# A change to a kernel

A Trainium2 kernel in raw Bass. Each change is traced through the code before it is run; then its result is given, and at the end why.

## The inputs

From the reference program:

~~~python
kernel_name = 'mk_conv_preact_d2_conv_nhwc32_b144b7'
_drawn_inputs = setup_inputs
def setup_inputs(seed: int = 0):
    np.random.seed(seed)
    _w = jnp.asarray
    def _rec_inputs():
        import jax
        import jax.numpy as jnp
        _gk = jax.random.key(seed)
        x = -7.109e-05 + 0.9999 * jax.random.normal(jax.random.fold_in(_gk, 1), (8, 512, 512, 32), jnp.float32)
        return x
    x = _rec_inputs()
    def _L0_conv_setup():
        import jax, jax.numpy as jnp
        import numpy as np
        B, H, Wd, C = (8, 512, 512, 32)
        MODES = 32
        key = jax.random.key(seed)
        k1, k2 = jax.random.split(key)
        x = jax.random.normal(k1, (B, H, Wd, C), dtype=jnp.float32)
        scale = (2.0 / (C + C)) ** 0.5
        W = jax.random.normal(k2, (MODES, MODES, C, C), dtype=jnp.float32) * scale
        return {'x': x, 'W': W}
    _L0_conv_all = _L0_conv_setup()
    _L0_conv_in = {k: v for k, v in _L0_conv_all.items() if k in ('W', )}
    del _L0_conv_all
    def _L1_conv_setup():
        import jax, jax.numpy as jnp
        import numpy as np
        from jax import lax
        EPSILON = 1e-06
        def _sobel_kernels(channels, dtype):
            kx = np.array([[1, 0, -1], [2, 0, -2], [1, 0, -1]], np.float32) / 4.0
            ky = np.array([[1, 2, 1], [0, 0, 0], [-1, -2, -1]], np.float32) / 4.0
            kx = jnp.asarray(np.tile(kx[:, :, None, None], [1, 1, 1, channels]), dtype)
            ky = jnp.asarray(np.tile(ky[:, :, None, None], [1, 1, 1, channels]), dtype)
            return (kx, ky)
        def _avg_pool3_same(x):
            dims, strides = ((1, 3, 3, 1), (1, 1, 1, 1))
            sums = lax.reduce_window(x, jnp.array(0, x.dtype), lax.add, dims, strides, 'SAME')
            ones = jnp.ones((1, x.shape[1], x.shape[2], 1), x.dtype)
            counts = lax.reduce_window(ones, jnp.array(0, x.dtype), lax.add, dims, strides, 'SAME')
            return sums / counts
        def _depthwise3(x, kernel):
            c = x.shape[-1]
            return lax.conv_general_dilated(x, kernel, window_strides=(1, 1), padding='SAME', dimension_numbers=('NHWC', 'HWIO', 'NHWC'), feature_group_count=c)
        key = jax.random.key(seed)
        x = jax.random.normal(key, (8, 512, 512, 32), dtype=jnp.float32)
        return {'x': x}
    _L1_conv_all = _L1_conv_setup()
    _L1_conv_in = {k: v for k, v in _L1_conv_all.items() if k in ()}
    del _L1_conv_all
    return {
        "x": x,
        "L0_conv_W": _L0_conv_in["W"],
    }
def setup_inputs(seed=0):
    import zlib
    import numpy as np
    out = dict(_drawn_inputs(seed))
    spreads = {}
    factors = {}
    for name, (base, spread) in spreads.items():
        noise = np.random.default_rng([zlib.crc32(name.encode()), seed]).standard_normal(out[name].shape)
        drawn = base * np.exp(spread * noise) if base else spread * noise
        out[name] = jnp.asarray(drawn.astype(out[name].dtype))
    for name, factor in factors.items():
        out[name] = (out[name] * factor).astype(out[name].dtype)
    return out
~~~

## The kernel

This version passes the check below. Parts that the changes do not touch are left out, as marked.

~~~python
from contextlib import ExitStack
import numpy as np
import concourse.bass as bass
from concourse import mybir
F32 = mybir.dt.float32
F32R = mybir.dt.float32r
ALU = mybir.AluOpType
ACT = mybir.ActivationFunctionType
AX = mybir.AxisListType
B, H, W, C = 8, 512, 512, 32
N = 512
MODES = 32
GROUP = 2
GROUPS = C // GROUP
BG = B * GROUPS
P = 128
RI = 2 * MODES
EPS_GN = 1e-5
EPS_GRAD = 1e-6
CG = 2
CH = C // CG
HG = GROUPS // CG
PH = 4
ROWS = P // PH
UP = W // PH
UG = UP + 2
SPAN = UG * GROUP
RB = 2
VALID = ROWS - 4
BLOCKS = (H - 8) // VALID
TILES = BLOCKS // RB
STRIP = 8
STRIP0 = H - STRIP
TURNS = CG * B
STEPS = TILES * HG
XSLOTS = 3
SIDE = P // 2
CW = 64
CHUNKS = W // CW
HB = H // P
XRING = 4
STREAMS = 2
SUB = CW // STREAMS
WPARTS = W // STREAMS // P
ZRING = 4
def tables():
    k = np.arange(MODES)
    ang = 2 * np.pi * np.outer(np.arange(N), k) / N
    cos, sin = np.cos(ang), np.sin(ang)
    fh = np.concatenate([cos, -sin], 1).reshape(HB, P, RI).transpose(1, 0, 2)
    at = np.arange(W)
    column = PH * (at % UP) + at // UP
    fw = np.stack([np.concatenate([cos, -sin], 1), np.concatenate([sin, cos], 1)], 1)[column]
# ... lines 54 to 56 left out
    rows = np.concatenate([cos * alpha, sin * alpha], 1).T / N
# ... lines 58 to 61 left out
    ew[:, 0, UP + 1] = 0.5 * (rows[:, -1] + rows[:, -2])
    ew[:, 1, UP + 1] = -(1.5 * rows[:, -1] + 0.5 * rows[:, -2])
    ew = np.tile(ew.reshape(RI, PH * UG), (2, 1))
    both = np.tile(np.concatenate([cos, -sin], 1).T / N, (2, 1))
    eh = np.concatenate([both[:, VALID * i:VALID * i + ROWS] for i in range(BLOCKS)] + [both[:, STRIP0:]] * (ROWS // STRIP), 1)
    pool = sum(np.eye(H, k=d) for d in (-1, 0, 1))
    pool[0] *= 1.5
# ... lines 69 to 72 left out
    hm = np.zeros((P, 3, 2, 2, P))
# ... lines 74 to 97 left out
def spectral_gradient_kernel(nc, x, w_modes, tab, out, od, strip_y):
    ctx = ExitStack()
    with ctx:
        def sb(name, shape, dt=F32, at=ctx):
            return at.enter_context(nc.sbuf_tensor(name, shape, dt))
        def ps(name, shape, at):
            return at.enter_context(nc.psum_tensor(name, shape, F32))
        def sem(name):
            return ctx.enter_context(nc.semaphore(name))
# ... lines 107 to 109 left out
        hmat = sb("hmat", [P, 3, 2, 2, P], F32R)
# ... lines 111 to 116 left out
        spectra = ExitStack()
        with spectra:
# ... lines 119 to 123 left out
            owner = sb("owner_t", [P, RB, B], at=spectra)
            ws_t = sb("ws_t", [RI, 2, P], at=spectra)
            wt = sb("wt", [P, MODES // 4, MODES, C], at=spectra)
            xs = sb("xs", [RI, B, C, MODES], at=spectra)
            ag = sb("ag", [P, B, GROUPS, 2], at=spectra)
            forward_pass(nc, sb, ps, sem, x, w_modes, tab, fh_t, fw_t, ident, ones, onerow, owner, ws_t, wt, xs, ag, eps_t)
            modes_pass(nc, sb, ps, sem, od, tab, ident, ones, onerow, owner, ws_t, wt, xs, ag, ew_hi, ew_lo,
                       eh_t, hmat, ghost_t, mean1, gscale, strip_mean, strip_scale)
        gradient_pass(nc, sb, ps, sem, x, out, od, strip_y, ew_hi, ew_lo, eh_t, hmat, ghost_t, mean1,
                      gscale, strip_mean, strip_scale, eps_t)
def need(engine, semaphore, count):
    if not (isinstance(count, int) and count <= 0):
        engine.wait_ge(semaphore, count)
def alone(engine, passed):
    engine.sem_inc(passed, 1)
def rolled(engine, count, body):
    body(0)
    with engine.Fori(1, count) as i:
        body(i)
def forward_pass(nc, sb, ps, sem, x, w_modes, tab, fh_t, fw_t, ident, ones, onerow, owner, ws_t, wt, xs, ag, eps_t):
    with ExitStack() as fwd:
# ... lines 145 to 151 left out
        xps = ps("xps", [RI, C * MODES], fwd)
# ... lines 153 to 157 left out
        modes_done, modes_used = sem("modes_done"), sem("modes_used")
        half_merged, passed = sem("half_merged"), sem("forward_passed")
# ... lines 160 to 163 left out
        TP = 512 // P
        PARTS = WPARTS * CH // TP
        with nc.Block() as block:
            @block.sync
            def _(sp):
                for t, name in loads:
                    sp.dma_start(t[:], tab[name]).then_inc(tables_in, 16)
                def image(b):
                    for k in range(CG):
                        for i in range(CHUNKS):
                            need(sp, z_done, (b * CG + k) * CHUNKS + i + 1 - XRING)
                            need(sp, chunk_counted, (b * CG + k) * CHUNKS + i + 1 - XRING)
                            sp.dma_start(xa[:, i % XRING], x_v[k * B + b, :, :, i * CW * CH:(i + 1) * CW * CH]
                                         ).then_inc(loaded[i % XRING], 16)
                rolled(sp, B, image)
            @block.gpsimd
            def _(pool):
                nc.gpsimd.memset(eps_t[:], EPS_GRAD)
                for r in range(4):
                    for s in range(MODES // 4):
                        pool.dma_start(wt[r * C:(r + 1) * C, s], w_v[r, :, s]).then_inc(weights_in, 16)
                pool.wait_ge(weights_in, 16 * MODES)
            @block.tensor
            def _(pe):
                pe.wait_ge(tables_in, 16 * len(loads))
                def image(b):
                    for k in range(CG):
                        blk = b * CG + k
                        for j in range(CHUNKS):
                            chunk = blk * CHUNKS + j
                            pe.wait_ge(loaded[j % XRING], 16 * (blk * (CHUNKS // XRING) + j // XRING + 1))
                            need(pe, z_used, chunk - ZRING + 1)
                            alone(pe, passed)
                            for t in range(HB):
                                for h in range(STREAMS):
                                    last = nc.tensor.matmul(
                                        zps[j % ZRING][h * RI:(h + 1) * RI], fh_t[:, t],
                                        xa[:, j % XRING, t, h * 512:(h + 1) * 512],
                                        start=(t == 0), stop=(t == HB - 1))
                            last.then_inc(z_done, 1)
                        pe.wait_ge(z_used, (blk + 1) * CHUNKS)
                        for o in range(PARTS):
                            need(pe, t_used, blk * PARTS + o - 1)
                            alone(pe, passed)
                            for c in range(TP):
                                part, ch = (o * TP + c) // CH, (o * TP + c) % CH
                                last = nc.tensor.transpose(tps[o % 2][:, c * P:(c + 1) * P],
                                                           zs[:, k, part * P:(part + 1) * P, ch], ident[:])
                            last.then_inc(t_done, 1)
                        if k == 0:
                            need(pe, modes_used, b)
                        for part in range(WPARTS):
                            pe.wait_ge(t_used, blk * PARTS + (part + 1) * (PARTS // WPARTS))
                            for h in range(STREAMS):
                                for ri in range(2):
                                    first, final = (part, h, ri) == (0, 0, 0), (part, h, ri) == (WPARTS - 1, STREAMS - 1, 1)
                                    last = nc.tensor.matmul(
                                        xps[:, k * 512:(k + 1) * 512], fw_t[:, part, h, ri],
                                        zt[:, part * CH:(part + 1) * CH, h, ri * MODES:(ri + 1) * MODES],
                                        start=first, stop=final)
                        last.then_inc(modes_done, 1)
                rolled(pe, B, image)
            @block.scalar
            def _(act):
                def image(b):
                    for k in range(CG):
                        blk = b * CG + k
                        for j in range(CHUNKS):
                            act.wait_ge(z_done, blk * CHUNKS + j + 1)
                            need(act, modes_done, blk - 1)
                            nc.scalar.activation(zs[:, k, j * SUB:(j + 1) * SUB], zps[j % ZRING][:],
                                                 ACT.Copy).then_inc(z_used, 1)
                        for o in range(PARTS):
                            act.wait_ge(t_done, blk * PARTS + o + 1)
                            need(act, modes_done, blk)
                            nc.scalar.activation(zt[:, o * TP:(o + 1) * TP], tps[o % 2][:],
                                                 ACT.Copy).then_inc(t_used, 1)
                    act.wait_ge(modes_done, (b + 1) * CG)
                    alone(act, passed)
                    nc.scalar.activation(xs[:, b], xps[:], ACT.Copy).then_inc(modes_used, 1)
                rolled(act, B, image)
            @block.vector
            def _(dve):
                def image(b):
                    for k in range(CG):
                        blk = b * CG + k
                        for i in range(CHUNKS):
                            dve.wait_ge(loaded[i % XRING], 16 * (blk * (CHUNKS // XRING) + i // XRING + 1))
                            if i == 0:
                                need(dve, half_merged, blk - 1)
                            v = xa[:, i % XRING].rearrange("p t (w c) -> p t w c", c=CH)
                            for g in range(HG):
                                last = nc.vector.bn_stats(bn[:, k, g, i], v[:, :, :, GROUP * g:GROUP * (g + 1)])
                            last.then_inc(chunk_counted, 1)
                        dve.wait_ge(chunk_counted, (blk + 1) * CHUNKS)
                        alone(dve, passed)
                        for g in range(HG):
                            last = nc.vector.bn_aggr(merged[:, k, g], bn[:, k, g])
                        last.then_inc(half_merged, 1)
                        dve.wait_ge(half_merged, blk + 1)
                        nc.vector.tensor_copy(ag[:, b, k * HG:(k + 1) * HG], merged[:, k])
                rolled(dve, B, image)
def modes_pass(nc, sb, ps, sem, od, tab, ident, ones, onerow, owner, ws_t, wt, xs, ag, ew_hi, ew_lo,
               eh_t, hmat, ghost_t, mean1, gscale, strip_mean, strip_scale):
    with ExitStack() as mod:
        split = sb("split", [P, B, C, 2, MODES], F32R, at=mod)
        mx = sb("mx", [RI, B, 2, 4, C], at=mod)
        prod = sb("prod", [RI, 2, B, C, 4], at=mod)
        part_sum = sb("part_sum", [RI, 2, BG], at=mod)
        sxy = sb("sxy", [RI, 2, BG], at=mod)
        dc = sb("dc", [1, B, C], at=mod)
        dc_parts = sb("dc_parts", [1, 2, B, C], F32R, at=mod)
        r0c = sb("r0c", [RI, B, C], at=mod)
        sx = sb("sx", [RI, B, 4, C], at=mod)
        xt = sb("xt", [P, MODES, B, 4], at=mod)
        wst = sb("wst", [P, MODES, C], at=mod)
        os = sb("os", [P, B * 4, MODES], at=mod)
        m0 = sb("m0", [P, BG], at=mod)
        v0 = sb("v0", [P, BG], at=mod)
        v1 = sb("v1", [P, BG], at=mod)
# ... lines 284 to 286 left out
        tmp = sb("tmp", [P, BG], at=mod)
        my = sb("my", [1, BG], at=mod)
        ew_raw = sb("ew_raw", [P, PH * UG], at=mod)
        hm_raw = sb("hm_raw", [P, 3, 2, 2, P], at=mod)
        small = ps("small", [P, 512], mod)
        ops = ps("ops", [P, 4, 512], mod)
        ops_t = [ps(f"ops_t{i}", [RI, 512], mod) for i in range(2)]
        link, part_link = sem("dve_link"), sem("part_link")
        sums_in, sums = sem("sums_in"), sem("sums")
        roots_in, roots = sem("roots_in"), sem("roots")
        raw_in, tables_hi = sem("raw_in"), sem("tables_hi")
        sx_done, wst_done, xt_ps, xt_done = sem("sx_done"), sem("wst_done"), sem("xt_ps"), sem("xt_done")
        mixed, os_done = sem("mixed"), sem("os_done")
        back, back_used = sem("back"), sem("back_used")
        modes_hi, modes_lo, mx_used = sem("modes_hi"), sem("modes_lo"), sem("mx_used")
        patched, stored = sem("modes_patched"), sem("modes_stored")
        passed = sem("modes_passed")
        TB = 4
        PARTS = MODES // 4
        def parts(engine, part):
            part(0)
            with engine.Fori(1, PARTS - 1) as s:
                part(s)
            part(PARTS - 1, last=True)
        def of_part(t, s):
            return t.rearrange("r b c (a e) -> r b a c e", a=4)[:, :, :, :, s]
        with nc.Block() as block:
            @block.vector
            def _(dve):
                V = nc.vector
                count = [0]
                def then(ins):
                    count[0] += 1
                    ins.then_inc(link, 1)
                    dve.wait_ge(link, count[0])
                def inverse_root(out, var, step):
                    dve.wait_ge(roots, step)
                    then(V.reciprocal(inv[:], root[:]))
                    then(V.tensor_tensor(tmp[:], inv[:], inv[:], ALU.mult))
                    then(V.tensor_tensor(tmp[:], tmp[:], var[:], ALU.mult))
                    then(V.tensor_scalar(tmp[:], tmp[:], -0.5, 1.5, ALU.mult, ALU.add))
                    then(V.tensor_tensor(out[:], inv[:], tmp[:], ALU.mult))
                V.tensor_copy(wst[:], wt[:, 0]).then_inc(wst_done, 1)
                dve.wait_ge(sums, 1)
                then(V.tensor_copy(m0[:], small[:, 0:BG]))
                agv = ag[:].rearrange("p b g s -> p (b g) s")
                then(V.tensor_tensor(tmp[:], agv[:, :, 0], m0[:], ALU.subtract))
                then(V.tensor_tensor(tmp[:], tmp[:], tmp[:], ALU.mult))
                V.tensor_tensor(v1[:], tmp[:], agv[:, :, 1], ALU.add).then_inc(sums_in, 1)
                dve.wait_ge(sums, 2)
                V.tensor_scalar(v0[:], small[:, 0:BG], EPS_GN, None, ALU.add).then_inc(roots_in, 1)
                inverse_root(r0, v0, 1)
                x0 = xs[0:1].rearrange("r b (g s) p -> r (b g) s p", s=GROUP)[:, :, :, 0]
                V.scalar_tensor_tensor(x0, m0[0:1, :, None].to_broadcast([1, BG, GROUP]), -float(H * W), x0,
                                       ALU.mult, ALU.add)
                then(V.tensor_copy(r0c[:].rearrange("r b (g s) -> r (b g) s", s=GROUP),
                                   r0[0:RI, :, None].to_broadcast([RI, BG, GROUP])))
                def scaled(s):
                    V.tensor_tensor(sx[:], of_part(xs[:], s), r0c[:, :, None, :].to_broadcast([RI, B, 4, C]),
                                    ALU.mult).then_inc(sx_done, 1)
                scaled(0)
                dve.wait_ge(tables_hi, 1)
                V.tensor_tensor(ew_lo[:], ew_raw[:], ew_hi[:].bitcast(F32), ALU.subtract)
                def part(s, last=False):
                    if not last:
                        dve.wait_ge(xt_ps, s + 1)
                        scaled(s + 1)
                        dve.wait_ge(mixed, s + 1)
                        alone(dve, passed)
                        V.tensor_copy(wst[:], wt[:, s + 1]).then_inc(wst_done, 1)
                    for v in range(2):
                        dve.wait_ge(modes_hi, 2 * s + v + 1)
                        alone(dve, passed)
                        ins = V.tensor_tensor(of_part(split[RI:P, :, :, v], s), mx[:, :, v],
                                              of_part(split[0:RI, :, :, v], s).bitcast(F32), ALU.subtract)
                    ins.then_inc(modes_lo, 1)
                    def then_part(step, ins):
                        ins.then_inc(part_link, 1)
                        dve.wait_ge(part_link, s * 2 + step)
                    y = mx[:, :, 0]
                    V.tensor_tensor(prod[:, 0].rearrange("r b c a -> r b a c"), y, of_part(xs[:], s), ALU.mult)
                    then_part(1, V.tensor_tensor(prod[:, 1].rearrange("r b c a -> r b a c"), y, y, ALU.mult))
                    if isinstance(s, int) and s == 0:
                        V.tensor_copy(dc[:], mx[0:1, :, 0, 0, :])
                        for row in (0, MODES):
                            for i in range(2):
                                ins = V.memset(prod[row:row + 1, i, :, :, 0], 0.0)
                        then(ins)
                    sums_of = prod[:].rearrange("r i b (g s) a -> r (i b g) (s a)", s=GROUP)
                    dst = sxy if isinstance(s, int) and s == 0 else part_sum
                    then_part(2, V.tensor_reduce(dst[:].rearrange("r i g -> r (i g)"), sums_of, axis=AX.X, op=ALU.add))
                    if dst is part_sum:
                        V.tensor_tensor(sxy[:], sxy[:], part_sum[:], ALU.add).then_inc(mx_used, 1)
                    else:
                        dve.sem_inc(mx_used, 1)
                    dve.wait_ge(mx_used, s + 1)
                parts(dve, part)
                V.tensor_reduce(my[:], dc[:].rearrange("r b (g s) -> r (b g) s", s=GROUP), axis=AX.X, op=ALU.add
                                ).then_inc(sums_in, 1)
                dve.wait_ge(sums, 4)
                then(V.tensor_tensor(tmp[:], v0[:], small[:, 0:BG], ALU.add))
                V.tensor_scalar(v1[:], tmp[:], EPS_GN, None, ALU.max).then_inc(roots_in, 1)
                then(V.tensor_tensor(mean1[:], m0[:], ops[:, 0, 0:BG], ALU.add))
                dcv = dc[:].rearrange("r b (g s) -> r (b g) s", s=GROUP)
                then(V.scalar_tensor_tensor(dcv, mean1[0:1, :, None].to_broadcast([1, BG, GROUP]), -float(H * W), dcv,
                                            ALU.mult, ALU.add))
                then(V.tensor_copy(dc_parts[:, 0], dc[:]))
                V.tensor_tensor(dc_parts[:, 1], dc[:], dc_parts[:, 0].bitcast(F32), ALU.subtract).then_inc(patched, 1)
                inverse_root(r0, v1, 2)
                then(V.tensor_tensor(tmp[:], r0[:], r0[:], ALU.mult))
# ... lines 397 to 404 left out
            def _(act):
                A = nc.scalar
                act.wait_ge(roots_in, 1)
                A.activation(root[:], v0[:], ACT.Sqrt).then_inc(roots, 1)
                act.wait_ge(raw_in, 16 * 4)
                A.activation(ew_hi[:], ew_raw[:], ACT.Copy).then_inc(tables_hi, 1)
                A.activation(hmat[:], hm_raw[:], ACT.Copy)
                def transposed(s):
                    act.wait_ge(xt_ps, s + 1)
                    xp = small[:].rearrange("p (b r q) -> p r q b", b=B, r=2)
                    for v, (r, scale) in enumerate([(0, 1.0), (1, -1.0), (1, 1.0), (0, 1.0)]):
                        last = A.activation(xt[:, :, :, v], xp[:, r], ACT.Copy, scale=scale)
                    last.then_inc(xt_done, 1)
                transposed(0)
                def part(s, last=False):
                    act.wait_ge(mixed, s + 1)
                    need(act, back, s * TB)
                    A.activation(os[:].rearrange("p v (k q) -> p k q v", k=4),
                                 ops[:, :, 0:256].rearrange("p k (q v) -> p k q v", v=32), ACT.Copy).then_inc(os_done, 1)
                    if not last:
                        transposed(s + 1)
                    need(act, mx_used, s)
                    flat = mx[:].rearrange("r b v a d -> r (b v a d)")
                    for i in range(TB):
                        act.wait_ge(back, s * TB + i + 1)
                        A.activation(flat[:, i * 512:(i + 1) * 512], ops_t[i % 2][:], ACT.Copy).then_inc(back_used, 1)
                    act.wait_ge(back_used, (s + 1) * TB)
                    alone(act, passed)
                    for v in range(2):
                        A.activation(of_part(split[0:RI, :, :, v], s), mx[:, :, v], ACT.Copy).then_inc(modes_hi, 1)
                parts(act, part)
                act.wait_ge(roots_in, 2)
                A.activation(root[:], v1[:], ACT.Sqrt).then_inc(roots, 1)
            @block.tensor
            def _(pe):
                T = nc.tensor
                agv = ag[:].rearrange("p b g s -> p (b g) s")
                T.matmul(small[:, 0:BG], ones[:], agv[:, :, 0], start=True, stop=True).then_inc(sums, 1)
                pe.wait_ge(sums_in, 1)
                T.matmul(small[:, 0:BG], ones[:], v1[:], start=True, stop=True).then_inc(sums, 1)
                pe.wait_ge(roots_in, 1)
                def transposes(s):
                    pe.wait_ge(sx_done, s + 1)
                    need(pe, xt_done, s)
                    alone(pe, passed)
                    for b in range(B):
                        last = T.transpose(small[:, b * RI:(b + 1) * RI],
                                           sx[:, b].rearrange("r a c -> r (a c)"), ident[0:RI, 0:RI])
                    last.then_inc(xt_ps, 1)
                transposes(0)
                def part(s, last=False):
                    pe.wait_ge(xt_done, s + 1)
                    pe.wait_ge(wst_done, s + 1)
                    need(pe, os_done, s)
                    alone(pe, passed)
                    for turn in range(4):
                        for q in range(MODES // 4):
                            for a in range(4):
                                k = (turn + a) % 4
                                rows = slice(C * a, C * (a + 1))
                                ins = T.matmul(
                                    ops[rows, k, q * 32:(q + 1) * 32], wst[rows, k * (MODES // 4) + q],
                                    xt[rows, k * (MODES // 4) + q].rearrange("c b v -> c (b v)"),
                                    start=True, stop=True)
                    ins.then_inc(mixed, 1)
                    if not last:
                        transposes(s + 1)
                    pe.wait_ge(os_done, s + 1)
                    for i in range(TB):
                        need(pe, back_used, s * TB + i - 1)
                        alone(pe, passed)
                        for k in range(4):
                            b, v = 2 * i + k // 2, k % 2
                            ins = T.transpose(
                                ops_t[i % 2][:, k * P:(k + 1) * P],
                                os[:, 4 * b + 2 * v:4 * b + 2 * v + 2].rearrange("p r q -> p (r q)"), ident[:])
                        ins.then_inc(back, 1)
                parts(pe, part)
                pe.wait_ge(sums_in, 2)
                T.matmul(small[:, 0:BG], ws_t[:, 0], sxy[:, 0], start=True, stop=False)
                T.matmul(small[:, 0:BG], ws_t[:, 1], sxy[:, 1], start=False, stop=True).then_inc(sums, 1)
                T.matmul(ops[:, 0, 0:BG], onerow[:], my[:], start=True, stop=True).then_inc(sums, 1)
            @block.sync
            def _(sp):
                for t, name in ((eh_t, "eh"), (ew_raw, "ew"), (hm_raw, "hm"), (ghost_t, "ghost")):
                    sp.dma_start(t[:], tab[name]).then_inc(raw_in, 16)
                sp.wait_ge(modes_lo, PARTS)
                for b in range(B):
                    sp.dma_start(od[b], split[:, b].rearrange("r d v p -> r (d v p)").bitcast(F32)).then_inc(stored, 16)
                sp.wait_ge(stored, 16 * B)
                sp.wait_ge(patched, 1)
                modes = od.rearrange("b r (c v p) -> r b c v p", v=2, c=C)
                for part in range(2):
                    sp.dma_start(modes[part * RI:part * RI + 1, :, :, 0, 0], dc_parts[:, part].bitcast(F32),
                                 allow_slow_non_contiguous=True).then_inc(stored, 16)
                sp.wait_ge(stored, 16 * (B + 2))
def gradient_pass(nc, sb, ps, sem, x, out, od, strip_y, ew_hi, ew_lo, eh_t, hmat, ghost_t, mean1,
                  gscale, strip_mean, strip_scale, eps_t):
    LAG_HI, LAG_LO, LAG_FIRST, LAG_SECOND, LAG_SQ, LAG_SUM, LAG_MAG, LAG_OUT = 1, 1, 2, 3, 3, 4, 5, 5
    PARTS = 3
    STAGES = 2
    HALF_G = 2 * UG
    with ExitStack() as gr:
# ... lines 508 to 532 left out
        passed = sem("gradient_passed")
        def turns(engine, turn):
            turn(0, 0)
            with engine.Fori(0, (TURNS - 2) // 2) as i:
# ... lines 537 to 558 left out
        def tail(lag):
            return [Step(TURNS, 0, CG, j, lag) for j in range(lag)]
# ... lines 561 to 571 left out
        def g_channel(parity, c):
            return g_t[:, parity, c // GROUP, :, :, c % GROUP]
        def g_columns(rows, parity, g, e):
            return g_t[rows, parity, g].rearrange("p h v c -> p (h v c)")[:, e * SPAN:(e + 1) * SPAN]
        def x_of(s, columns=slice(0, UG)):
            return xb[:, s.slot, :, columns, s.channels]
        def wide(t):
            return t.rearrange("p r (u c) -> p r u c", c=GROUP)
# ... lines 580 to 587 left out
        with nc.Block() as block:
            @block.sync
            def _(sp):
                def load(n, k, columns=range(PH)):
                    for e in columns:
                        for r in range(RB):
# ... lines 594 to 614 left out
                def store(n, k, e):
# ... lines 616 to 618 left out
                    if k == 0:
                        sp.dma_start(out[n, 0:2, e, :].rearrange("h (u c) -> h u c", c=CH),
                                     xb[e * ROWS:e * ROWS + 2, slot, 0, 1:1 + UP, :]).then_inc(x_out[e], 16)
                    sp.dma_start(dst, xb[first:first + VALID, slot, :, 1:1 + UP, :]).then_inc(x_out[e], 16)
                def turn(n, last=False):
                    for k in range(TILES):
                        sp.wait_ge(out_done, n * STEPS + (k + 1) * HG)
# ... lines 626 to 650 left out
                for cg in range(CG):
                    sp.wait_ge(out_done, TURNS * STEPS + (cg + 1) * HG)
                    for b in range(B):
                        for e in range(PH):
                            rows, r = of_strip(b, e, 2)
                            sp.dma_start(out[cg * B + b, STRIP0 + 2:, e, :].rearrange("h (u c) -> h u c", c=CH),
                                         xb[rows, cg, r, 1:1 + UP, :]).then_inc(x_out[e], 16)
                for e in range(PH):
                    sp.wait_ge(x_out[e], stores(TURNS - 1, TILES - 1) + 16 * B * CG)
            @block.gpsimd
            def _(pool):
                for slot in range(XSLOTS):
                    for column in (0, UG - 1):
                        nc.gpsimd.memset(xb[:, slot, :, column, :], 0.0).then_inc(cleared, 1)
                for two in range(2):
                    nc.gpsimd.memset(mag[:, two, 0, UP * GROUP:], 0.0).then_inc(cleared, 1)
                def fetch(m, c):
                    src = od[m % B].rearrange("(t r) (d v) -> r t d v", t=2, d=C)[:, :, bass.ds(m // B % CG * CH + c, 1), :]
                    for half in range(2):
                        pool.dma_start(raw[half * SIDE:(half + 1) * SIDE, c % STAGES],
                                       src.rearrange("r t d v -> r (t d) v")).then_inc(staged[c % STAGES], 16)
                def twice(n, c):
                    pool.wait_ge(staged[c % STAGES], 2 * 16 * (n * (CH // STAGES) + c // STAGES + 1))
                    pool.wait_ge(g_ps, 2 * ((n + 1) * CH + c + 1 - STAGES))
                    alone(pool, passed)
                    nc.gpsimd.tensor_copy(stage[:, c % STAGES],
                                          raw[:, c % STAGES, :, None, :].to_broadcast([P, 2, 2, 2 * MODES])).then_inc(doubled, 1)
                    pool.wait_ge(doubled, n * CH + c + 1)
                    alone(pool, passed)
                for c in range(STAGES):
                    fetch(1, c)
                def put_aside(n, pair):
                    pool.wait_ge(strip_copied, n * (HG // 2) + pair + 1)
                    for e in range(PH):
                        pool.dma_start(strip_y[n // (ROWS // STRIP), e, n % (ROWS // STRIP), :, 2 * pair:2 * pair + 2],
                                       aside[e * ROWS:e * ROWS + STRIP, 2 * pair:2 * pair + 2]).then_inc(strip_out, 16)
                def turn(n, parity):
                    if isinstance(n, int) and n == TURNS:
                        return
                    for c in range(CH):
                        following = c + STAGES
                        if isinstance(n, int) and n + 1 >= TURNS:
                            continue
                        twice(n, c)
                        fetch(n + 1 + following // CH, following % CH)
                    for pair in range(HG // 2):
                        put_aside(n, pair)
                turns(pool, turn)
                for slot in range(STAGES):
                    pool.wait_ge(staged[slot], 2 * 16 * ((TURNS - 1) * (CH // STAGES) + 1))
            @block.tensor
            def _(pe):
                T = nc.tensor
# ... lines 704 to 818 left out
            def _(act):
                A = nc.scalar
# ... lines 821 to 892 left out
            def _(dve):
                V = nc.vector
# ... lines 895 to 949 left out
def kernel(x, L0_conv_W):
# ... lines 951 to 953 left out
    tab = tables()
# ... lines 955 to 957 left out
    aps = {n: nc.dram_tensor(n, a.shape, mybir.dt.from_np(a.dtype), kind="ExternalInput").ap()
           for n, a in arrays.items()}
    out = nc.dram_tensor("out_dram", (TURNS, H, PH, UP * CH), F32, kind="ExternalOutput").ap()
    od = nc.dram_tensor("mixed_modes", (B, P, 2 * C * MODES), F32, kind="Internal").ap()
    strip_y = nc.dram_tensor("strip_y", (TURNS * STRIP // ROWS, PH, ROWS // STRIP, STRIP, HG, SPAN), F32, kind="Internal").ap()
# ... lines 963 to 967 left out
~~~

## The check

Each version is built for the chip and then run in the instruction-level simulator with its race detector on. The run must end, and the outputs must be finite and agree with the reference within bounds. A version can fail by a data race, a semaphore race, a deadlock, NaN or inf, wrong values, a read of memory that it has not written, or a refusal by the build. The simulator fills memory that was never written with NaN and refuses most reads of bytes that still belong to an earlier tile.

## Change 1, to the kernel above

~~~diff
--- before.py
+++ after.py
@@ -47,7 +47,8 @@
     k = np.arange(MODES)
     ang = 2 * np.pi * np.outer(np.arange(N), k) / N
     cos, sin = np.cos(ang), np.sin(ang)
-    fh = np.concatenate([cos, -sin], 1).reshape(HB, P, RI).transpose(1, 0, 2)
+    order = k.reshape(4, MODES // 4).T.reshape(-1)
+    fh = np.concatenate([cos[:, order], -sin[:, order]], 1).reshape(HB, P, RI).transpose(1, 0, 2)
     at = np.arange(W)
     column = PH * (at % UP) + at // UP
     fw = np.stack([np.concatenate([cos, -sin], 1), np.concatenate([sin, cos], 1)], 1)[column]
@@ -62,7 +63,7 @@
     ew[:, 0, UP + 1] = 0.5 * (rows[:, -1] + rows[:, -2])
     ew[:, 1, UP + 1] = -(1.5 * rows[:, -1] + 0.5 * rows[:, -2])
     ew = np.tile(ew.reshape(RI, PH * UG), (2, 1))
-    both = np.tile(np.concatenate([cos, -sin], 1).T / N, (2, 1))
+    both = np.tile(np.concatenate([cos[:, order], -sin[:, order]], 1).T / N, (2, 1))
     eh = np.concatenate([both[:, VALID * i:VALID * i + ROWS] for i in range(BLOCKS)] + [both[:, STRIP0:]] * (ROWS // STRIP), 1)
     pool = sum(np.eye(H, k=d) for d in (-1, 0, 1))
     pool[0] *= 1.5
@@ -124,7 +125,7 @@
             owner = sb("owner_t", [P, RB, B], at=spectra)
             ws_t = sb("ws_t", [RI, 2, P], at=spectra)
             wt = sb("wt", [P, MODES // 4, MODES, C], at=spectra)
-            xs = sb("xs", [RI, B, C, MODES], at=spectra)
+            xs = sb("xs", [RI, B, MODES, C], at=spectra)
             ag = sb("ag", [P, B, GROUPS, 2], at=spectra)
             forward_pass(nc, sb, ps, sem, x, w_modes, tab, fh_t, fw_t, ident, ones, onerow, owner, ws_t, wt, xs, ag, eps_t)
             modes_pass(nc, sb, ps, sem, od, tab, ident, ones, onerow, owner, ws_t, wt, xs, ag, ew_hi, ew_lo,
@@ -240,7 +241,7 @@
                                                  ACT.Copy).then_inc(t_used, 1)
                     act.wait_ge(modes_done, (b + 1) * CG)
                     alone(act, passed)
-                    nc.scalar.activation(xs[:, b], xps[:], ACT.Copy).then_inc(modes_used, 1)
+                    nc.scalar.activation(xs[:, b], xps[:].rearrange("r (c p) -> r p c", p=MODES), ACT.Copy).then_inc(modes_used, 1)
                 rolled(act, B, image)
             @block.vector
             def _(dve):
@@ -267,16 +268,15 @@
                eh_t, hmat, ghost_t, mean1, gscale, strip_mean, strip_scale):
     with ExitStack() as mod:
         split = sb("split", [P, B, C, 2, MODES], F32R, at=mod)
-        mx = sb("mx", [RI, B, 2, 4, C], at=mod)
-        prod = sb("prod", [RI, 2, B, C, 4], at=mod)
-        part_sum = sb("part_sum", [RI, 2, BG], at=mod)
+        mx = sb("mx", [RI, 2, B, 2, 4 * C], at=mod)
+        prod = sb("prod", [RI, B, 4 * C], at=mod)
+        total = sb("total", [RI, 2, B, 4 * C], at=mod)
         sxy = sb("sxy", [RI, 2, BG], at=mod)
         dc = sb("dc", [1, B, C], at=mod)
         dc_parts = sb("dc_parts", [1, 2, B, C], F32R, at=mod)
         r0c = sb("r0c", [RI, B, C], at=mod)
         sx = sb("sx", [RI, B, 4, C], at=mod)
-        xt = sb("xt", [P, MODES, B, 4], at=mod)
-        wst = sb("wst", [P, MODES, C], at=mod)
+        xt = sb("xt", [P, 2, MODES, B, 4], at=mod)
         os = sb("os", [P, B * 4, MODES], at=mod)
         m0 = sb("m0", [P, BG], at=mod)
         v0 = sb("v0", [P, BG], at=mod)
@@ -287,15 +287,15 @@
         tmp = sb("tmp", [P, BG], at=mod)
         my = sb("my", [1, BG], at=mod)
         ew_raw = sb("ew_raw", [P, PH * UG], at=mod)
-        hm_raw = sb("hm_raw", [P, 3, 2, 2, P], at=mod)
-        small = ps("small", [P, 512], mod)
+        hm_raw = split[:].rearrange("p b c v m -> p (b c v m)").bitcast(F32)[:, 0:12 * P]
+        small = [ps(f"small{i}", [P, 512], mod) for i in range(2)]
         ops = ps("ops", [P, 4, 512], mod)
         ops_t = [ps(f"ops_t{i}", [RI, 512], mod) for i in range(2)]
         link, part_link = sem("dve_link"), sem("part_link")
         sums_in, sums = sem("sums_in"), sem("sums")
         roots_in, roots = sem("roots_in"), sem("roots")
         raw_in, tables_hi = sem("raw_in"), sem("tables_hi")
-        sx_done, wst_done, xt_ps, xt_done = sem("sx_done"), sem("wst_done"), sem("xt_ps"), sem("xt_done")
+        sx_done, xt_ps, xt_done = sem("sx_done"), sem("xt_ps"), sem("xt_done")
         mixed, os_done = sem("mixed"), sem("os_done")
         back, back_used = sem("back"), sem("back_used")
         modes_hi, modes_lo, mx_used = sem("modes_hi"), sem("modes_lo"), sem("mx_used")
@@ -303,13 +303,12 @@
         passed = sem("modes_passed")
         TB = 4
         PARTS = MODES // 4
-        def parts(engine, part):
-            part(0)
-            with engine.Fori(1, PARTS - 1) as s:
-                part(s)
-            part(PARTS - 1, last=True)
         def of_part(t, s):
-            return t.rearrange("r b c (a e) -> r b a c e", a=4)[:, :, :, :, s]
+            return t[:, :, 4 * s:4 * s + 4, :]
+        def mixed_of(s, v):
+            return mx[:, s % 2, :, v].rearrange("r b (a c) -> r b c a", a=4)
+        def of_modes(rows, s, v):
+            return split[rows, :, :, v, 4 * s:4 * s + 4]
         with nc.Block() as block:
             @block.vector
             def _(dve):
@@ -326,65 +325,68 @@
                     then(V.tensor_tensor(tmp[:], tmp[:], var[:], ALU.mult))
                     then(V.tensor_scalar(tmp[:], tmp[:], -0.5, 1.5, ALU.mult, ALU.add))
                     then(V.tensor_tensor(out[:], inv[:], tmp[:], ALU.mult))
-                V.tensor_copy(wst[:], wt[:, 0]).then_inc(wst_done, 1)
                 dve.wait_ge(sums, 1)
-                then(V.tensor_copy(m0[:], small[:, 0:BG]))
+                then(V.tensor_copy(m0[:], small[0][:, 0:BG]))
                 agv = ag[:].rearrange("p b g s -> p (b g) s")
                 then(V.tensor_tensor(tmp[:], agv[:, :, 0], m0[:], ALU.subtract))
                 then(V.tensor_tensor(tmp[:], tmp[:], tmp[:], ALU.mult))
                 V.tensor_tensor(v1[:], tmp[:], agv[:, :, 1], ALU.add).then_inc(sums_in, 1)
                 dve.wait_ge(sums, 2)
-                V.tensor_scalar(v0[:], small[:, 0:BG], EPS_GN, None, ALU.add).then_inc(roots_in, 1)
+                V.tensor_scalar(v0[:], small[0][:, 0:BG], EPS_GN, None, ALU.add).then_inc(roots_in, 1)
                 inverse_root(r0, v0, 1)
-                x0 = xs[0:1].rearrange("r b (g s) p -> r (b g) s p", s=GROUP)[:, :, :, 0]
-                V.scalar_tensor_tensor(x0, m0[0:1, :, None].to_broadcast([1, BG, GROUP]), -float(H * W), x0,
-                                       ALU.mult, ALU.add)
+                x0 = xs[0:1, :, 0, :].rearrange("r b (g s) -> r b g s", s=GROUP)
+                for b in range(B):
+                    own = m0[0:1, b * GROUPS:(b + 1) * GROUPS, None].to_broadcast([1, GROUPS, GROUP])
+                    V.scalar_tensor_tensor(x0[:, b], own, -float(H * W), x0[:, b], ALU.mult, ALU.add)
                 then(V.tensor_copy(r0c[:].rearrange("r b (g s) -> r (b g) s", s=GROUP),
                                    r0[0:RI, :, None].to_broadcast([RI, BG, GROUP])))
                 def scaled(s):
+                    if s > 0:
+                        dve.wait_ge(xt_ps, s)
                     V.tensor_tensor(sx[:], of_part(xs[:], s), r0c[:, :, None, :].to_broadcast([RI, B, 4, C]),
                                     ALU.mult).then_inc(sx_done, 1)
                 scaled(0)
                 dve.wait_ge(tables_hi, 1)
                 V.tensor_tensor(ew_lo[:], ew_raw[:], ew_hi[:].bitcast(F32), ALU.subtract)
-                def part(s, last=False):
-                    if not last:
-                        dve.wait_ge(xt_ps, s + 1)
+                def then_part(ins):
+                    ins.then_inc(part_link, 1)
+                    part_count[0] += 1
+                    dve.wait_ge(part_link, part_count[0])
+                part_count = [0]
+                for s in range(PARTS):
+                    if s + 1 < PARTS:
                         scaled(s + 1)
-                        dve.wait_ge(mixed, s + 1)
-                        alone(dve, passed)
-                        V.tensor_copy(wst[:], wt[:, s + 1]).then_inc(wst_done, 1)
                     for v in range(2):
                         dve.wait_ge(modes_hi, 2 * s + v + 1)
-                        alone(dve, passed)
-                        ins = V.tensor_tensor(of_part(split[RI:P, :, :, v], s), mx[:, :, v],
-                                              of_part(split[0:RI, :, :, v], s).bitcast(F32), ALU.subtract)
+                        ins = V.tensor_tensor(of_modes(slice(RI, P), s, v), mixed_of(s, v),
+                                              of_modes(slice(0, RI), s, v).bitcast(F32), ALU.subtract)
                     ins.then_inc(modes_lo, 1)
-                    def then_part(step, ins):
-                        ins.then_inc(part_link, 1)
-                        dve.wait_ge(part_link, s * 2 + step)
-                    y = mx[:, :, 0]
-                    V.tensor_tensor(prod[:, 0].rearrange("r b c a -> r b a c"), y, of_part(xs[:], s), ALU.mult)
-                    then_part(1, V.tensor_tensor(prod[:, 1].rearrange("r b c a -> r b a c"), y, y, ALU.mult))
-                    if isinstance(s, int) and s == 0:
-                        V.tensor_copy(dc[:], mx[0:1, :, 0, 0, :])
+                    y = mx[:, s % 2, :, 0]
+                    for i, other in enumerate((of_part(xs[:], s).rearrange("r b a c -> r b (a c)"), y)):
+                        if s == 0:
+                            last = V.tensor_tensor(total[:, i], y, other, ALU.mult)
+                            continue
+                        then_part(V.tensor_tensor(prod[:], y, other, ALU.mult))
+                        last = V.tensor_tensor(total[:, i], total[:, i], prod[:], ALU.add)
+                    last.then_inc(mx_used, 1)
+                    dve.wait_ge(mx_used, s + 1)
+                    if s == 0:
+                        V.tensor_copy(dc[:], mx[0:1, 0, :, 0, 0:C])
                         for row in (0, MODES):
                             for i in range(2):
-                                ins = V.memset(prod[row:row + 1, i, :, :, 0], 0.0)
-                        then(ins)
-                    sums_of = prod[:].rearrange("r i b (g s) a -> r (i b g) (s a)", s=GROUP)
-                    dst = sxy if isinstance(s, int) and s == 0 else part_sum
-                    then_part(2, V.tensor_reduce(dst[:].rearrange("r i g -> r (i g)"), sums_of, axis=AX.X, op=ALU.add))
-                    if dst is part_sum:
-                        V.tensor_tensor(sxy[:], sxy[:], part_sum[:], ALU.add).then_inc(mx_used, 1)
-                    else:
-                        dve.sem_inc(mx_used, 1)
-                    dve.wait_ge(mx_used, s + 1)
-                parts(dve, part)
+                                ins = V.memset(total[row:row + 1, i, :, 0:C], 0.0)
+                        then_part(ins)
+                half, quarter = prod[:, :, 0:2 * C], prod[:, :, 2 * C:3 * C]
+                for i in range(2):
+                    then_part(V.tensor_tensor(half, total[:, i, :, 0:2 * C], total[:, i, :, 2 * C:], ALU.add))
+                    then_part(V.tensor_tensor(quarter, half[:, :, 0:C], half[:, :, C:], ALU.add))
+                    last = V.tensor_reduce(sxy[:, i].rearrange("r (b g) -> r b g", b=B),
+                                           quarter.rearrange("r b (g s) -> r b g s", s=GROUP), axis=AX.X, op=ALU.add)
+                    then_part(last)
                 V.tensor_reduce(my[:], dc[:].rearrange("r b (g s) -> r (b g) s", s=GROUP), axis=AX.X, op=ALU.add
                                 ).then_inc(sums_in, 1)
                 dve.wait_ge(sums, 4)
-                then(V.tensor_tensor(tmp[:], v0[:], small[:, 0:BG], ALU.add))
+                then(V.tensor_tensor(tmp[:], v0[:], small[0][:, 0:BG], ALU.add))
                 V.tensor_scalar(v1[:], tmp[:], EPS_GN, None, ALU.max).then_inc(roots_in, 1)
                 then(V.tensor_tensor(mean1[:], m0[:], ops[:, 0, 0:BG], ALU.add))
                 dcv = dc[:].rearrange("r b (g s) -> r (b g) s", s=GROUP)
@@ -408,86 +410,97 @@
                 A.activation(root[:], v0[:], ACT.Sqrt).then_inc(roots, 1)
                 act.wait_ge(raw_in, 16 * 4)
                 A.activation(ew_hi[:], ew_raw[:], ACT.Copy).then_inc(tables_hi, 1)
-                A.activation(hmat[:], hm_raw[:], ACT.Copy)
+                A.activation(hmat[:], hm_raw.rearrange("p (v d n m) -> p v d n m", v=3, d=2, n=2), ACT.Copy)
                 def transposed(s):
                     act.wait_ge(xt_ps, s + 1)
-                    xp = small[:].rearrange("p (b r q) -> p r q b", b=B, r=2)
+                    if s > 1:
+                        act.wait_ge(mixed, s - 1)
+                    xp = small[s % 2][:].rearrange("p (b r q) -> p r q b", b=B, r=2)
                     for v, (r, scale) in enumerate([(0, 1.0), (1, -1.0), (1, 1.0), (0, 1.0)]):
-                        last = A.activation(xt[:, :, :, v], xp[:, r], ACT.Copy, scale=scale)
+                        last = A.activation(xt[:, s % 2, :, :, v], xp[:, r], ACT.Copy, scale=scale)
                     last.then_inc(xt_done, 1)
-                transposed(0)
-                def part(s, last=False):
+                def columns(s):
+                    if s > 0:
+                        act.wait_ge(back, s * TB)
                     act.wait_ge(mixed, s + 1)
-                    need(act, back, s * TB)
                     A.activation(os[:].rearrange("p v (k q) -> p k q v", k=4),
                                  ops[:, :, 0:256].rearrange("p k (q v) -> p k q v", v=32), ACT.Copy).then_inc(os_done, 1)
-                    if not last:
-                        transposed(s + 1)
-                    need(act, mx_used, s)
-                    flat = mx[:].rearrange("r b v a d -> r (b v a d)")
+                def results(s):
+                    if s > 1:
+                        act.wait_ge(mx_used, s - 1)
+                        act.wait_ge(modes_lo, s - 1)
+                    flat = mx[:, s % 2].rearrange("r b v c -> r (b v c)")
                     for i in range(TB):
                         act.wait_ge(back, s * TB + i + 1)
                         A.activation(flat[:, i * 512:(i + 1) * 512], ops_t[i % 2][:], ACT.Copy).then_inc(back_used, 1)
                     act.wait_ge(back_used, (s + 1) * TB)
-                    alone(act, passed)
                     for v in range(2):
-                        A.activation(of_part(split[0:RI, :, :, v], s), mx[:, :, v], ACT.Copy).then_inc(modes_hi, 1)
-                parts(act, part)
+                        A.activation(of_modes(slice(0, RI), s, v), mixed_of(s, v), ACT.Copy).then_inc(modes_hi, 1)
+                for i in range(PARTS + 2):
+                    if i < PARTS:
+                        transposed(i)
+                    if i >= 2:
+                        results(i - 2)
+                    if 1 <= i <= PARTS:
+                        columns(i - 1)
                 act.wait_ge(roots_in, 2)
                 A.activation(root[:], v1[:], ACT.Sqrt).then_inc(roots, 1)
             @block.tensor
             def _(pe):
                 T = nc.tensor
                 agv = ag[:].rearrange("p b g s -> p (b g) s")
-                T.matmul(small[:, 0:BG], ones[:], agv[:, :, 0], start=True, stop=True).then_inc(sums, 1)
+                T.matmul(small[0][:, 0:BG], ones[:], agv[:, :, 0], start=True, stop=True).then_inc(sums, 1)
                 pe.wait_ge(sums_in, 1)
-                T.matmul(small[:, 0:BG], ones[:], v1[:], start=True, stop=True).then_inc(sums, 1)
+                T.matmul(small[0][:, 0:BG], ones[:], v1[:], start=True, stop=True).then_inc(sums, 1)
                 pe.wait_ge(roots_in, 1)
                 def transposes(s):
                     pe.wait_ge(sx_done, s + 1)
-                    need(pe, xt_done, s)
-                    alone(pe, passed)
+                    if s > 1:
+                        pe.wait_ge(xt_done, s - 1)
                     for b in range(B):
-                        last = T.transpose(small[:, b * RI:(b + 1) * RI],
+                        last = T.transpose(small[s % 2][:, b * RI:(b + 1) * RI],
                                            sx[:, b].rearrange("r a c -> r (a c)"), ident[0:RI, 0:RI])
                     last.then_inc(xt_ps, 1)
-                transposes(0)
-                def part(s, last=False):
+                def mix(s):
                     pe.wait_ge(xt_done, s + 1)
-                    pe.wait_ge(wst_done, s + 1)
-                    need(pe, os_done, s)
-                    alone(pe, passed)
+                    if s > 0:
+                        pe.wait_ge(os_done, s)
                     for turn in range(4):
                         for q in range(MODES // 4):
                             for a in range(4):
                                 k = (turn + a) % 4
                                 rows = slice(C * a, C * (a + 1))
                                 ins = T.matmul(
-                                    ops[rows, k, q * 32:(q + 1) * 32], wst[rows, k * (MODES // 4) + q],
-                                    xt[rows, k * (MODES // 4) + q].rearrange("c b v -> c (b v)"),
+                                    ops[rows, k, q * 32:(q + 1) * 32], wt[rows, s, k * (MODES // 4) + q],
+                                    xt[rows, s % 2, k * (MODES // 4) + q].rearrange("c b v -> c (b v)"),
                                     start=True, stop=True)
                     ins.then_inc(mixed, 1)
-                    if not last:
-                        transposes(s + 1)
+                def back_to_rows(s):
                     pe.wait_ge(os_done, s + 1)
                     for i in range(TB):
-                        need(pe, back_used, s * TB + i - 1)
-                        alone(pe, passed)
+                        if s * TB + i > 1:
+                            pe.wait_ge(back_used, s * TB + i - 1)
                         for k in range(4):
                             b, v = 2 * i + k // 2, k % 2
                             ins = T.transpose(
                                 ops_t[i % 2][:, k * P:(k + 1) * P],
                                 os[:, 4 * b + 2 * v:4 * b + 2 * v + 2].rearrange("p r q -> p (r q)"), ident[:])
                         ins.then_inc(back, 1)
-                parts(pe, part)
+                for i in range(PARTS + 2):
+                    if i < PARTS:
+                        transposes(i)
+                    if i >= 2:
+                        back_to_rows(i - 2)
+                    if 1 <= i <= PARTS:
+                        mix(i - 1)
                 pe.wait_ge(sums_in, 2)
-                T.matmul(small[:, 0:BG], ws_t[:, 0], sxy[:, 0], start=True, stop=False)
-                T.matmul(small[:, 0:BG], ws_t[:, 1], sxy[:, 1], start=False, stop=True).then_inc(sums, 1)
+                T.matmul(small[0][:, 0:BG], ws_t[:, 0], sxy[:, 0], start=True, stop=False)
+                T.matmul(small[0][:, 0:BG], ws_t[:, 1], sxy[:, 1], start=False, stop=True).then_inc(sums, 1)
                 T.matmul(ops[:, 0, 0:BG], onerow[:], my[:], start=True, stop=True).then_inc(sums, 1)
             @block.sync
             def _(sp):
                 for t, name in ((eh_t, "eh"), (ew_raw, "ew"), (hm_raw, "hm"), (ghost_t, "ghost")):
-                    sp.dma_start(t[:], tab[name]).then_inc(raw_in, 16)
+                    sp.dma_start(t if name == "hm" else t[:], tab[name].rearrange("p v d n m -> p (v d n m)") if name == "hm" else tab[name]).then_inc(raw_in, 16)
                 sp.wait_ge(modes_lo, PARTS)
                 for b in range(B):
                     sp.dma_start(od[b], split[:, b].rearrange("r d v p -> r (d v p)").bitcast(F32)).then_inc(stored, 16)
~~~

### Trace

1. The diff in order.
 - `tables()`: a permutation `order` is applied to `fh` and to `both` (which feeds `eh`).
 - `xs` becomes [RI, B, MODES, C]. The forward ACT copy writes it through a rearranged `xps`.
 - `mx` gets two slots. `prod` shrinks, `total` is new, and `part_sum` and `wst` go. `xt` gets two slots.
 - `hm_raw` becomes a view of `split`, and `small` becomes two PSUM tensors.
 - `wst_done` goes. `of_part` is rewritten, `parts` goes, and `mixed_of` and `of_modes` are added.
 - DVE: `x0` is done per image, `scaled` contains its own wait, and the loop is a Python loop with sums kept in `total`.
 - ACT: `transposed`, `columns` and `results` run in a skewed loop of `PARTS + 2` trips.
 - PE: `transposes`, `mix` and `back_to_rows` run in the same skewed loop.
 - SP: the `hm` load goes through the flat view.

2. Mode order. `k.reshape(4, 8).T.reshape(-1)` is 0, 8, 16, 24, 1, 9, ... so position 4s+a holds mode 8a+s. The old `of_part` took mode 8a+s for part s, and the new one takes positions 4s..4s+3. `wt[rows, s, ...]` is the slice that the old code copied into `wst`. `eh` uses the same order. Position 0 is still mode 0, so the `dc` patch at column 0 holds. Some lines of `tables` are left out; the printed ones agree.

3. Layout of `xs`. `xps[:].rearrange("r (c p) -> r p c", p=MODES)` is [64, 32, 32] and `xs[:, b]` is [64, 32, 32], so the shapes match. In `x0`, `xs[0:1, :, 0, :]` split by group gives [1, 8, 16, 2], and each `x0[:, b]` is [1, 16, 2] against `own` [1, 16, 2]. This is legal.

4. PSUM space. `small` takes 2 banks, `ops` 4 and `ops_t` 2, eight in total, which is what a partition has.

5. SBUF space. The changes are mx +8192, prod -4096, part_sum -1024, total +8192, xt +4096, wst -4096 and hm_raw -6144, a net of +5120 bytes. The printed shapes in this phase:
 - wt 32768, xs 32768, split 65536, mx 16384, total 8192 and xt 8192 make 163840.
 - prod, sx and os at 4096 each bring 176128.
 - ag, ws_t, sxy, dc and r0c at 1024 each, dc_parts 2048 and owner 64 bring 183360.
 - m0, v0, v1, tmp and my at 512 each and ew_raw 2080 bring 188000.
 - hmat adds 6144, giving 194144.
 The rest (inv, root, r0, the tables, ghost_t, statistics) has its shapes left out. Sizes implied by their uses, apart from ghost_t, add about 14.0 KB, near 208.2 KB against about 212,800 bytes. The total cannot be completed, and no printed line shows an overflow.

6. Does `hm_raw` inside `split` clash with the results? SP loads it, ACT waits `raw_in` for 64, then copies it to `hmat`. The first ACT write of `split` is later on the same queue, behind the wait on `back_used`, which ACT's own later activations raise, and DVE writes `split[RI:P]` only after `modes_hi`. The view has 12·128 = 1536 elements, the size of the old array. The order is closed by `act.wait_ge(raw_in, 16 * 4)`, the `back_used` wait ahead of ACT's write, and the `modes_hi` chain.

7. Slots. `small[s % 2]` is rewritten by `transposes(s)` after `xt_done >= s-1`, which means `transposed(s-2)` has read it. `xt[:, s % 2]` is rewritten after `mixed >= s-1`, which means `mix(s-2)` is complete. `sx` has one slot, guarded by `dve.wait_ge(xt_ps, s)`. For s=2 these waits are xt_done 1, mixed 1 and xt_ps 2, all correct as hazard guards. `mx` slots are released by `mx_used` and `modes_lo` at s-1, apart from part 0's copy into `dc`, which reads slot 0 after the `mx_used` increment, and DVE reads them after `modes_hi`.

8. Progress is the next question, since the engines now run with different skews. PE and ACT run two parts ahead of the results, while DVE calls `scaled(s + 1)` only one part ahead. Trips by hand:
 - DVE prologue: `scaled(0)` raises `sx_done` to 1. The `tables_hi` wait is met by ACT before its loop.
 - PE i=0: `transposes(0)` waits `sx_done >= 1`, then raises `xt_ps` to 1.
 - ACT i=0: `transposed(0)` raises `xt_done` to 1.
 - DVE s=0: `scaled(1)` waits `xt_ps >= 1` and raises `sx_done` to 2. DVE then goes to `dve.wait_ge(modes_hi, 2 * s + v + 1)`, that is `modes_hi >= 1`.
 - PE i=1: `transposes(1)` waits `sx_done >= 2` and raises `xt_ps` to 2. No `back_to_rows` is called. `mix(0)` raises `mixed` to 1.
 - ACT i=1: `transposed(1)` raises `xt_done` to 2, and `columns(0)` raises `os_done` to 1.

9. Trip i=2 on PE. The loop calls `transposes(2)` first, whose first line is `pe.wait_ge(sx_done, s + 1)`, so `sx_done >= 3`. The value is 2. The third increment belongs to `scaled(2)`, which DVE calls at the top of s=1. DVE is still in s=0 at `modes_hi >= 1`.

10. Who can raise `modes_hi`? Only `results(0)` on ACT. In ACT's trip i=2 it comes after `transposed(2)`, which waits `xt_ps >= 3`, and that needs PE's `transposes(2)`. Even past that, `results(0)` waits `back >= 1`, and `back` is raised only in `back_to_rows(0)`, which PE calls after `transposes(2)` in the same trip. So PE waits on DVE (`sx_done` 3), DVE waits on ACT (`modes_hi` 1), and ACT waits on PE (`xt_ps` 3).

11. Could another increment open the cycle? `sx_done` is incremented only in `scaled`, called once before the loop and once per DVE part but the last: 1 + 1 = 2 by that point. `xt_ps` is incremented only in `transposes`, and has reached 2. `modes_hi` is 0. PE may pull weight loads ahead, but the Trainium skill keeps matmuls in program order, and nothing lets one pass its own queue's semaphore wait. The cycle holds on every schedule.

12. Remaining places, briefly. `then_part` uses `part_count`, which is assigned before its first call. The sum over `total` folds 128 to 64 to 32 columns, then pairs of channels, giving [64, 8, 16] for `sxy[:, i]`; the shapes agree. The operands of `of_modes` and `mixed_of` are both [64, 8, 32, 4]. In the trips before the stall, PE writes `small[1]` while ACT reads `small[0]`, which are different banks, and `ops` is read only after `mixed`. No earlier race or unwritten read appears in the printed lines.

13. Weighing. The cycle at part 2 is certain and comes before any modes are produced. An SBUF overflow at build is possible only through hidden sizes and is not shown. The forecast is that the forward pass completes, then PE, ACT and DVE stop in the modes pass with `sx_done` at 2, `xt_ps` at 2 and `modes_hi` at 0: a deadlock.

Verdict before the run: it deadlocks (chance of passing: 2 in 100).

### Result

The version deadlocked.

~~~text
DeadlockException: Deadlock detected!
simulate(): machine quiescent with 14 timeline(s) still parked — deadlock:
  Core 0: DVE waits for ACT, ACT waits for PE, PE waits for DVE.
  The program has branches, so an instruction said to be still to come may never run.
  Core 0: DVE is stuck at I-1639 (TensorTensor, kernel.py:361): modes_hi (Sem130) is 0 and must be >= 1. ACT I-1829 (Activation, kernel.py:438) would add 1, but comes 9 instructions after I-1815, where ACT is stuck; 15 more instructions would add to it.
  Core 0: ACT is stuck at I-1815 (EventSe
~~~

## Trying a fix

Steps 9 and 10 found this cycle. The message's I-1639, with `modes_hi` at 0 of 1, is DVE in part 0; ACT's stop at I-1815 comes 14 instructions before I-1829, which would raise it. The message is cut there, so `xt_ps` and `sx_done` rest on those steps. `scaled(2)` must precede that DVE wait.

~~~diff
--- before.py
+++ after.py
@@ -347,4 +347,5 @@
                                     ALU.mult).then_inc(sx_done, 1)
                 scaled(0)
+                scaled(1)
                 dve.wait_ge(tables_hi, 1)
                 V.tensor_tensor(ew_lo[:], ew_raw[:], ew_hi[:].bitcast(F32), ALU.subtract)
@@ -355,6 +356,6 @@
                 part_count = [0]
                 for s in range(PARTS):
-                    if s + 1 < PARTS:
-                        scaled(s + 1)
+                    if s + 2 < PARTS:
+                        scaled(s + 2)
                     for v in range(2):
                         dve.wait_ge(modes_hi, 2 * s + v + 1)
~~~

DVE now runs `scaled(2)` in part 0 after `xt_ps` 2, so PE's `transposes(2)` finds `sx_done` 3 and `back_to_rows(0)` can follow. Each later `scaled(s + 2)` needs only an earlier PE trip; eight calls remain, and `sx` stays guarded by `xt_ps`. No space is added, and the build was already passed. What remains is a hidden second fault: a race over `prod`, `mx` or `split`, or wrong values from the new mode order. Chance of passing: 82 in 100.

The patched version failed with a data race.

~~~text
RaceCondition: Single-core race (core 0)
WRITE(prod) without proper synchronization with prior op READ(prod) which is DVE instruction #1205, but this WRITE is only synchronized with DVE instructions through #1204.
Prior Instruction I-1661 : DVE TensorTensor wait:S[part_link]>=2 out=[dt.float32@total_set:[[2048, 64], [1, 1024]]] in=[dt.float32@total_set:[[2048, 64], [1, 1024]], dt.float32@prod_set:[[1024, 64], [1, 1024]]] op=AluOpType.add 
Current Instruction I-1662 : DVE TensorTensor out=[dt.float32@prod_set:[[1024, 64], [1, 1024]]] in=[dt.float32@mx_set+2048:[[4096, 64], [256, 8], [1, 128]], dt.float32@mx_set+2048:[[4096, 64], [256, 8], [1, 128]]] op=AluOpType.mult  update:S[part_link]++1
~~~

### A second try, on top of the first

The first cause was right: the deadlock is gone, and a second fault of the change shows. I-1661 has no offset in `total` and waits `part_link` >= 2, one count from part 0's memsets and one from the first product. It is part 1's `i == 0` sum and reads `prod`. I-1662 reads `mx_set+2048`, slot 1 of `mx`, and is the `i == 1` product, which overwrites `prod`. No wait lies between them, so it is synchronised only through #1204, while the read is #1205. The change's single `prod` buffer for both products brought this in. With the single buffer, the repair must make the first sum complete before the second product. `then_part` supplies that without a second buffer. Elsewhere on `prod`, the `mx_used` wait separates parts, and `then_part` separates the two folds.

~~~diff
--- before.py
+++ after.py
@@ -370,4 +370,6 @@
                         then_part(V.tensor_tensor(prod[:], y, other, ALU.mult))
                         last = V.tensor_tensor(total[:, i], total[:, i], prod[:], ALU.add)
+                        if i == 0:
+                            then_part(last)
                     last.then_inc(mx_used, 1)
                     dve.wait_ge(mx_used, s + 1)
~~~

The first sum now raises `part_link`, and DVE waits for it before the second product, so the read of `prod` is complete. `part_count` follows the added counts, three for each of parts 1 to 7, and the wait needs only DVE itself, so no cycle arises. No bytes are added. The second sum keeps `mx_used`. The remaining risks are a later race in `split` or in left-out lines, or wrong values. Chance of passing: 84 in 100.

The patched version passed the check.

The passing run confirms both repairs together. The first patch alone had ended the deadlock and reached the race. The patched version was not run on a chip. The patch cures the fault and keeps every part of the change. The second try's three counts for each of parts 1 to 7 are the total with the patch; the patch itself adds one count to the two that each of those parts had. The first cause says "comes 14 instructions before I-1829"; the message says "comes 9 instructions after I-1815", and 14 is only the difference of the labels.

## Why change 1 failed

Each queue meets its waits in order, as the code shows, so a producer must run as far ahead as its consumers do before they release the first result. Before the change, PE and ACT finished a part after looking only one part ahead.

The race has its own rule, which the second message states: a write must be synchronised with an earlier read of the same bytes, even when both instructions are on DVE. Before the change, the two products had separate halves of `prod`, and the wait on `mx_used` came before the next part wrote them.

A chip would hang too in the failing version, because the semaphore cycle does not depend on timing (not run).

The trace in hindsight. Steps 8 to 11 decided the deadlock and hold. The message confirms the three-engine cycle and `modes_hi` at 0. It does not print `sx_done` or `xt_ps`; their value of 2 in step 13 follows from the code.

Step 12 leaves a gap: its race check looks only as far as the stall and does not examine the reuse of `prod` between `i == 0` and `i == 1` in later parts. The first try's run reported that reuse as a race, and the patched version passed once the wait was added.

The byte counts in step 5 recompute to +5120 and 194144. Its remainder of about 14.0 KB rested on left-out shapes, and step 2 rested partly on left-out lines of `tables`. The runs settle both doubts for the check: the program was built and simulated, and the patched version, with the same mode order and the same tensors, gave values within bounds.

To carry over. When loops on several engines are skewed into a software pipeline, count how many parts ahead each producer runs and compare it with each consumer's demand before the first result is released. Run the trip where the skewed stages first overlap by hand. Then trace past the stall as well: where a change shrinks a buffer, look for a wait between the last read of the old value and the next write, even on one engine.
